# A change to a kernel

A Trainium2 kernel in raw Bass. Each change is traced through the code before it is run; then its result is given, and at the end why.

## The inputs

The reference program's inputs, by name, type and shape:

~~~text
L0_attn_x: float32 [4, 1024, 256]
L0_attn_w_attn: float32 [768, 256]
L0_attn_w_proj: float32 [256, 256]
L0_ffn_gate_w: float32 [8, 256]
L0_ffn_gate_b: float32 [8]
L0_ffn_expert_bias: float32 [8]
L0_ffn_w1: float32 [8, 256, 1024]
L0_ffn_b1: float32 [8, 1024]
L0_ffn_w2: float32 [8, 1024, 256]
L0_ffn_b2: float32 [8, 256]
~~~

## The kernel

This version passes the check below.

~~~python
from contextlib import ExitStack
import concourse.bass as bass
from concourse import mybir
F32 = mybir.dt.float32
F16 = mybir.dt.float16
BF16 = mybir.dt.bfloat16
I32 = mybir.dt.int32
ALU = mybir.AluOpType
ACT = mybir.ActivationFunctionType
X_AX = mybir.AxisListType.X
B, T, D = 4, 1024, 256
NT = B * T
NC = NT // 128
CPB = T // 128
H = 16
E = 8
F = 1024
NS = NT // 128 + E - 1
XSH = 10
C_ID, C_MASK, C_BD, C_HM, C_WT, C_SL, C_T, C_N = (0, 128, 256, 384, 392, 400, 439, 440)
D_RST, D_P, D_C32, D_N = (0, 256, 384, 416)
class Engine:
    def __init__(self, sem):
        self.sem, self.count, self.items, self.seen = sem, 0, [], {}
    def wait(self, *tokens):
        for t in tokens:
            if t is None:
                continue
            sem, v = t
            if self.seen.get(id(sem), 0) < v:
                self.seen[id(sem)] = v
                self.items.append(lambda e, sem=sem, v=v: e.wait_ge(sem, v))
    def do(self, fn, *tokens, sig=True):
        self.wait(*tokens)
        if sig:
            self.count += 1
            self.items.append(lambda e: fn(e).then_inc(self.sem, 1))
            return (self.sem, self.count)
        self.items.append(fn)
        return None
    def dma(self, fn, slot, *tokens):
        self.wait(*tokens)
        slot.count += 16
        self.items.append(lambda e: fn(e).then_inc(slot.sem, 16))
        return (slot.sem, slot.count)
    def run(self, e):
        for f in self.items:
            f(e)
class Slot:
    def __init__(self, sem):
        self.sem, self.count = sem, 0
def program(nc, x, wall, wp, gb, eb, w1, b1, w2, b2, cst, cst2, tri, out):
    ctx = ExitStack()
    with ctx:
        def sb(name, shape, dt):
            return ctx.enter_context(nc.sbuf_tensor(name, shape, dt))
        def sem(name):
            return ctx.enter_context(nc.semaphore(name))
        def slot(name):
            return Slot(sem(name))
        PS = [ctx.enter_context(nc.psum_tensor(f"ps{i}", [128, 512], F32)) for i in range(8)]
        W = sb("W", [128, E * 8192], F16)
        ST = sb("ST", [128, 4096], F32)
        CT = sb("CT", [128, C_N], F32)
        XR = [sb(f"XR{i}", [128, 512], F32) for i in range(3)]
        xT = sb("xT", [128, 2, 128], F32)
        WA = sb("WA", [128, 2, 776], F32)
        WP = sb("WP", [128, 2, 256], F32)
        QK = sb("QK", [128, 512], F32)
        VB = [sb(f"VB{i}", [128, 16 * 128], F32) for i in range(2)]
        qkT = sb("qkT", [128, 4, 128], F32)
        QM = sb("QM", [128, 16, 128], F32)
        SM = sb("SM", [128, 16, 128], F32)
        CU = sb("CU", [128, 2, 128], F32)
        PR = sb("PR", [128, 2, 128], F32)
        RC = sb("RC", [128, 256], F32)
        yT = sb("yT", [128, 2, 128], F32)
        SS = sb("SS", [128, 2, 128], F32)
        L = sb("L", [128, NC, E], F32)
        GBE = sb("GBE", [128, 2, E], F32)
        st6 = sb("st6", [128, 6], F32)
        mv = sb("mv", [128, 2], F32)
        rs = sb("rs", [128, 1], F32)
        nv = sb("nv", [128, 4], F32)
        nvi = sb("nvi", [128, 1], I32)
        tri16 = sb("tri16", [128, 128], BF16)
        one16 = sb("one16", [128, 128], BF16)
        id16 = sb("id16", [128, 128], F16)
        B1 = sb("B1", [128, E, 8], F32)
        B1S = sb("B1S", [128, E * 8], F32)
        MX = sb("MX", [128, E, 2], F32)
        MXA = sb("MXA", [128, E, 2], F32)
        BM = sb("BM", [128, E], F32)
        BMA = sb("BMA", [128, E], F32)
        ea = sb("ea", [128, E, 2], I32)
        eb1 = sb("eb1", [128, E], I32)
        Eh = sb("Eh", [128, E], I32)
        ti = sb("ti", [128, E, 4], I32)
        SC = sb("SC", [128, E, 4], I32)
        TA = sb("TA", [128, E], F32)
        TG = sb("TG", [128, E], F32)
        es = sb("es", [128, NS], I32)
        ids = sb("ids", [128, NS], I32)
        scr = nc.dram_tensor("scr", [NT, 512], F32, kind="Internal").ap()
        outr = out.rearrange("b t d -> (b t) d")
        xr = x.rearrange("b t d -> (b t) d")
        pe, ve, ac, po, sp = (Engine(sem(n)) for n in ("s_pe", "s_ve", "s_ac", "s_po", "s_sp"))
        def cc(a, n, p=128):
            return CT[0:p, a:a + n]
        k_ct, k_wa, k_wp, k_sm = slot("k_ct"), slot("k_wa"), slot("k_wp"), slot("k_sm")
        k_x = [slot(f"k_x{i}") for i in range(3)]
        k_st = slot("k_st")
        k_scr = [slot(f"k_scr{i}") for i in range(3)]
        def load_x(c):
            return sp.dma(lambda e: e.dma_start(XR[c % 3][:, 256:512], xr[c * 128:(c + 1) * 128, :]),
                          k_x[c % 3], *t_free.get(c, ()))
        t_free = {}
        t_x = {}
        t_x[0] = load_x(0)
        t_ct = sp.dma(lambda e: e.dma_start(CT[:, :], cst), k_ct)
        t_wa = sp.dma(lambda e: e.dma_start(WA[:, :, :], wall), k_wa)
        t_x[1] = load_x(1)
        t_gb = sp.dma(lambda e: e.dma_start(GBE[:, 0, :], gb), k_sm)
        t_eb = sp.dma(lambda e: e.dma_start(GBE[:, 1, :], eb), k_sm)
        t_b1 = sp.dma(lambda e: e.dma_start(B1[:, :, :], b1), k_sm)
        t_wp = sp.dma(lambda e: e.dma_start(WP[:, :, :], wp), k_wp)
        z0 = po.do(lambda e: e.memset(VB[0][:, :], 0.0))
        z1 = po.do(lambda e: e.memset(VB[1][:, :], 0.0))
        t_zv = [z0, z1]
        t_one = po.do(lambda e: e.memset(one16[:, :], 1.0))
        t_tr = sp.dma(lambda e: e.dma_start(QM[:, 0, :], tri), slot("k_tri"))
        t_tri = po.do(lambda e: e.tensor_copy(tri16[:, :], QM[:, 0, :]), t_tr)
        t_id16 = po.do(lambda e: e.tensor_copy(id16[:, :], cc(C_ID, 128)), t_ct)
        def load_w(ex, *tokens):
            a = sp.dma(lambda e: e.dma_start(ST[:, 0:2048], w1[ex]), k_st, *tokens)
            b = sp.dma(lambda e: e.dma_start(ST[:, 2048:4096], w2[ex]), k_st)
            return b
        t_st = load_w(0)
        tk = {}
        def g(what, c):
            return tk.get((what, c))
        def stage_norm(c):
            xb = XR[c % 3]
            a = ve.do(lambda e: e.bn_stats(st6[:, :], xb[:, 256:512]), t_x[c])
            a = ve.do(lambda e: e.bn_aggr(mv[:, :], st6[:, :]), a)
            a = ve.do(lambda e: e.tensor_scalar(nv[:, 0:1], mv[:, 1:2], 1e-5, None, ALU.add), a)
            a = ve.do(lambda e: e.tensor_scalar(nvi[:, 0:1], nv[:, 0:1].bitcast(I32), 1, None,
                                                ALU.logical_shift_right), a)
            a = ve.do(lambda e: e.tensor_scalar(rs[:, :].bitcast(I32), nvi[:, 0:1], -1.0, float(0x5f3759df),
                                                ALU.mult, ALU.add), a)
            for _ in range(3):
                a = po.do(lambda e: e.tensor_scalar(nv[:, 1:2], rs[:, :], rs[:, 0:1], nv[:, 0:1],
                                                    ALU.mult, ALU.mult), a)
                a = po.do(lambda e: e.tensor_scalar(nv[:, 2:3], nv[:, 1:2], -0.5, 1.5, ALU.mult, ALU.add), a)
                a = po.do(lambda e: e.tensor_tensor(rs[:, :], rs[:, :], nv[:, 2:3], ALU.mult), a)
            tk["rs", c] = a
        def stage_xn(c):
            xb = XR[c % 3]
            tk["xn", c] = ve.do(lambda e: e.tensor_scalar(
                xb[:, 0:256], xb[:, 256:512], mv[:, 0:1], rs[:, 0:1], ALU.subtract, ALU.mult),
                tk["rs", c])
        def pe_xt(c):
            for k in range(2):
                a = pe.do(lambda e, k=k: e.transpose(PS[7][:, k * 128:(k + 1) * 128],
                                                     XR[c % 3][:, k * 128:(k + 1) * 128], cc(C_ID, 128)),
                          g("xn", c), t_ct, g("res", c - 3), g("xT", c - 1), sig=(k == 1))
            tk["pxT", c] = a
            tk["xT", c] = ac.do(lambda e: e.activation(
                xT[:, :, :], PS[7][:, 0:256].rearrange("p (k n) -> p k n", k=2), ACT.Copy),
                a, g("pvg", c - 1))
        def pe_qk(c):
            for k in range(2):
                a = pe.do(lambda e, k=k: e.matmul(PS[0][:, :], xT[:, k, :], WA[:, k, 0:512],
                                                  start=(k == 0), stop=(k == 1)),
                          t_wa, g("xT", c), g("qk", c - 1), sig=(k == 1))
            tk["pqk", c] = a
            tk["re", c] = ac.do(lambda e: e.activation(QK[:, :], PS[0][:, :], ACT.Relu), a,
                                g("pqT", c - 1), g("pst", c - 1))
            tk["ex", c] = ac.do(lambda e: e.activation(PS[0][:, :], PS[0][:, :], ACT.Exp), tk["re", c])
            tk["qk", c] = ve.do(lambda e: e.scalar_tensor_tensor(
                QK[:, :], PS[0][:, :], 1.0, QK[:, :], ALU.min, ALU.add), tk["ex", c])
        def pe_vg(c):
            for k in range(2):
                a = pe.do(lambda e, k=k: e.matmul(PS[1][:, 0:264], xT[:, k, :], WA[:, k, 512:776],
                                                  start=(k == 0), stop=(k == 1)),
                          g("xT", c), g("lg", c - 1), sig=(k == 1))
            tk["pvg", c] = a
            vb = VB[c % 2]
            for q in range(2):
                dst = vb[:, q * 1024:(q + 1) * 1024]
                dst = bass_diag(dst)
                b = ve.do(lambda e, q=q, dst=dst: e.tensor_copy(
                    dst, PS[1][:, q * 128:(q + 1) * 128].rearrange("p (h e) -> p h e", h=8)),
                    a, t_zv[c % 2], g("ppv", c - 2), g("pst", c - 2))
            tk["v", c] = b
            tk["lg", c] = ve.do(lambda e: e.tensor_tensor(L[:, c, :], PS[1][:, 256:264], GBE[:, 0, :], ALU.add),
                                t_gb, t_b1)
        def bass_diag(ap):
            return ap.rearrange("p (h e) -> p h e", h=8)[:, :, 0:16]
        def pe_tr(c):
            for i in range(4):
                a = pe.do(lambda e, i=i: e.transpose(PS[2][:, i * 128:(i + 1) * 128],
                                                     QK[:, i * 128:(i + 1) * 128], cc(C_ID, 128)),
                          g("qk", c), g("qm0", c - 1), g("qkT", c - 1), sig=(i == 3))
            tk["pqT", c] = a
            tk["qkT", c] = ac.do(lambda e: e.activation(
                qkT[:, :, :], PS[2][:, :].rearrange("p (k n) -> p k n", k=4), ACT.Copy),
                a, g("ppv", c - 1), g("cum", c - 1), g("pr", c - 1))
            qa = qkT[:, 0:1, :].broadcast_to((128, 8, 128))
            hm = cc(C_HM, 8).rearrange("p (h o) -> p h o", o=1).broadcast_to((128, 8, 128))
            tk["qm0", c] = ve.do(lambda e: e.tensor_tensor(QM[:, 0:8, :], qa, hm, ALU.mult),
                                 tk["qkT", c], g("psc", c - 1), t_tri)
            for h in range(8):
                b = ac.do(lambda e, h=h: e.activation(QM[:, 8 + h, :], qkT[:, 1, :], ACT.Copy,
                                                      scale=cc(C_HM + h, 1)), tk["qkT", c], g("psc", c - 1),
                          sig=(h == 7))
            tk["qm1", c] = b
            for q in range(2):
                init = 0.0 if c % CPB == 0 else CL[:, q:q + 1]
                tk["cum", c] = ve.do(lambda e, q=q, init=init: e.tensor_tensor_scan(
                    CU[:, q, :], onef[:, :], qkT[:, 2 + q, :], init, ALU.mult, ALU.add),
                    t_onef, g("cl", c - 1), g("pr", c - 1))
            tk["cl", c] = ve.do(lambda e: e.tensor_copy(CL[:, :], CU[:, :, 127]), tk["cum", c])
            tk["pr", c] = po.do(lambda e: e.tensor_tensor(PR[:, :, :], CU[:, :, :], qkT[:, 0:2, :], ALU.mult),
                                tk["cum", c], tk["qkT", c], g("pden", c - 1))
        def pe_sc(c, i):
            bank = PS[3 + i % 2]
            gr = i // 2
            a = pe.do(lambda e: e.matmul(bank[:, :], qkT[:, 2 + gr, :],
                                         QM[:, 4 * i:4 * i + 4, :].rearrange("p h n -> p (h n)"),
                                         start=True, stop=True),
                      g("qkT", c), g("qm0", c) if gr == 0 else g("qm1", c), t_tri,
                      g("sm", (c, i - 2)) if i >= 2 else g("sm", (c - 1, i + 2)))
            if i == 3:
                tk["psc", c] = a
            msk = CT[:, C_MASK:C_MASK + 128].rearrange("p (o n) -> p o n", o=1).broadcast_to((128, 4, 128))
            tk["sm", (c, i)] = ve.do(lambda e: e.tensor_tensor(
                SM[:, 4 * i:4 * i + 4, :], bank[:, :].rearrange("p (h n) -> p h n", h=4), msk, ALU.mult),
                a, g("ppv", c - 1))
        def pe_pv(c, q):
            first = c % CPB == 0
            vb = VB[c % 2]
            dst = PS[5][:, q * 128:(q + 1) * 128]
            if not first:
                pe.do(lambda e: e.matmul(dst, SS[:, q, :], qkT[:, q, :], start=True, stop=False),
                      g("ss", c - 1), g("y", c - 1), sig=False)
            for h in range(8):
                hh = 8 * q + h
                a = pe.do(lambda e, h=h, hh=hh: e.matmul(
                    dst, vb[:, q * 1024 + h * 112:q * 1024 + h * 112 + 128], SM[:, hh, :],
                    start=(first and h == 0), stop=(h == 7)),
                    g("v", c), g("sm", (c, hh // 4)), g("y", c - 1), sig=(h == 7))
            if q == 1:
                tk["ppv", c] = a
        def pe_den(c):
            a = pe.do(lambda e: e.matmul(PS[5][:, 256:512], cc(C_BD, 128),
                                         PR[:, :, :].rearrange("p q n -> p (q n)"), start=True, stop=True),
                      g("pr", c), g("y", c - 1))
            tk["pden", c] = a
            b = ve.do(lambda e: e.tensor_scalar(RC[:, :], PS[5][:, 256:512], 1e-6, None, ALU.add),
                      a, g("ppv", c))
            b = ve.do(lambda e: e.reciprocal(RC[:, :], RC[:, :]), b)
            tk["y", c] = ve.do(lambda e: e.tensor_tensor(
                yT[:, :, :], PS[5][:, 0:256].rearrange("p (q n) -> p q n", q=2),
                RC[:, :].rearrange("p (q n) -> p q n", q=2), ALU.mult), b, g("ppr", c - 1))
        def pe_state(c):
            if c % CPB == CPB - 1:
                tk["pst", c] = g("ppv", c)
                return
            for q in range(2):
                vd = bass_diag(VB[c % 2][:, q * 1024:(q + 1) * 1024])
                a = pe.do(lambda e, q=q, vd=vd: e.matmul(
                    PS[6][:, q * 128:(q + 1) * 128], QK[:, 256 + q * 128:384 + q * 128], vd,
                    start=(c % CPB == 0 and q == 0), stop=True, skip_group_check=True),
                    g("v", c), g("qk", c), g("ss", c - 1), g("ss", c - 2), sig=(q == 1))
            tk["pst", c] = a
            tk["ss", c] = ve.do(lambda e: e.tensor_tensor(
                SS[:, :, :], PS[6][:, 0:256].rearrange("p (q n) -> p q n", q=2),
                cc(C_BD, 128).rearrange("p (q n) -> p q n", q=1).broadcast_to((128, 2, 128)), ALU.mult), a, g("ppv", c))
        def pe_proj(c):
            for q in range(2):
                a = pe.do(lambda e, q=q: e.matmul(PS[7][:, 256:512], yT[:, q, :], WP[:, q, :],
                                                  start=(q == 0), stop=(q == 1)),
                          t_wp, g("y", c), g("xT", c + 2), sig=(q == 1))
            tk["ppr", c] = a
            xb = XR[c % 3]
            tk["res", c] = ve.do(lambda e: e.tensor_tensor(xb[:, 256:512], xb[:, 256:512],
                                                           PS[7][:, 256:512], ALU.add), a)
            tk["st", c] = sp.dma(lambda e: e.dma_start(scr[c * 128:(c + 1) * 128, :], xb[:, :]),
                                 k_scr[c % 3], tk["res", c])
            t_free[c + 3] = (tk["st", c], g("pxT", c))
            if c + 3 < NC:
                t_x[c + 3] = load_x(c + 3)
        tw = {}
        def weights(c):
            nonlocal t_st
            ex, ph = c // 4, c % 4
            o = ex * 8192
            if ph == 0:
                for i in range(2):
                    a = ve.do(lambda e, i=i: e.tensor_reduce(MX[:, ex, i:i + 1], ST[:, i * 2048:(i + 1) * 2048],
                                                             X_AX, ALU.max, apply_absolute_value=True), t_st)
                tw["max"] = po.do(lambda e: e.partition_all_reduce(
                    MXA[:, ex, :], MX[:, ex, :], 128, bass.bass_isa.ReduceOp.max), a)
            if ph == 1:
                a = ve.do(lambda e: e.tensor_scalar(ea[:, ex, :], MXA[:, ex, :].bitcast(I32), 23, None,
                                                    ALU.logical_shift_right), tw["max"])
                a = ve.do(lambda e: e.tensor_scalar(ea[:, ex, :], ea[:, ex, :], 80, 240, ALU.max, ALU.min), a)
                b = ve.do(lambda e: e.scalar_tensor_tensor(
                    Eh[:, ex:ex + 1], ea[:, ex, 0:1], 9.0, eb1[:, ex:ex + 1], ALU.add, ALU.max), a, t_eb1)
                ve.do(lambda e: e.tensor_scalar(ti[:, ex, 0:2], ea[:, ex, :], -1.0, 268.0, ALU.mult, ALU.add))
                ve.do(lambda e: e.tensor_scalar(ti[:, ex, 2:3], Eh[:, ex:ex + 1], -1.0, 268.0,
                                                ALU.mult, ALU.add), b)
                a = ve.do(lambda e: e.scalar_tensor_tensor(
                    TAi[:, ex, 0:1], ea[:, ex, 0:1], 117.0, Eh[:, ex:ex + 1], ALU.add, ALU.subtract))
                a = ve.do(lambda e: e.scalar_tensor_tensor(
                    TAi[:, ex, 1:2], ea[:, ex, 1:2], -155.0, Eh[:, ex:ex + 1], ALU.add, ALU.add))
                a = ve.do(lambda e: e.tensor_scalar(TAi[:, ex, :], TAi[:, ex, :], 1, 254, ALU.max, ALU.min), a)
                ve.do(lambda e: e.tensor_scalar(SC[:, ex, 0:3], ti[:, ex, 0:3], 23, None,
                                                ALU.logical_shift_left), a)
                a = ve.do(lambda e: e.tensor_scalar(TAs[:, ex, :], TAi[:, ex, :], 23, None,
                                                    ALU.logical_shift_left), a)
                tw["sc"] = ve.do(lambda e: e.tensor_scalar(
                    B1S[:, ex * 8:(ex + 1) * 8], B1[:, ex, :], SC[:, ex, 2:3].bitcast(F32), None, ALU.mult), a)
            if ph in (1, 2):
                i = ph - 1
                src = ST[:, i * 2048:(i + 1) * 2048]
                s = SC[:, ex, i:i + 1].bitcast(F32)
                hi = W[:, o + i * 4096:o + i * 4096 + 2048]
                lo = W[:, o + i * 4096 + 2048:o + i * 4096 + 4096]
                a = ac.do(lambda e: e.activation(hi, src, ACT.Copy, scale=s), tw["sc"])
                a = ve.do(lambda e: e.scalar_tensor_tensor(lo, src, s, hi, ALU.mult, ALU.subtract), a)
                tw["w", ex] = a
            if ph == 2 and ex + 1 < E:
                t_st = load_w(ex + 1, tw["w", ex])
        onef = sb("onef", [128, 128], F32)
        CL = sb("CL", [128, 2], F32)
        TAi = sb("TAi", [128, E, 2], I32)
        TAs = sb("TAs", [128, E, 2], I32)
        t_onef = po.do(lambda e: e.memset(onef[:, :], 1.0))
        a = ve.do(lambda e: e.tensor_reduce(BM[:, :], B1[:, :, :], X_AX, ALU.max, apply_absolute_value=True), t_b1)
        a = po.do(lambda e: e.partition_all_reduce(BMA[:, :], BM[:, :], 128, bass.bass_isa.ReduceOp.max), a)
        a = ve.do(lambda e: e.tensor_scalar(eb1[:, :], BMA[:, :].bitcast(I32), 23, None,
                                            ALU.logical_shift_right), a)
        a = ve.do(lambda e: e.tensor_scalar(eb1[:, :], eb1[:, :], 80, 240, ALU.max, ALU.min), a)
        t_eb1 = ve.do(lambda e: e.tensor_scalar(eb1[:, :], eb1[:, :], 1.0, None, ALU.add), a)
        stage_norm(0)
        stage_xn(0)
        pe_xt(0)
        pe_qk(0)
        pe_vg(0)
        pe_tr(0)
        stage_norm(1)
        stage_xn(1)
        t_x[2] = load_x(2)
        for c in range(NC):
            nxt = c + 1 < NC
            pe_sc(c, 0)
            pe_sc(c, 1)
            if nxt:
                pe_xt(c + 1)
            if c > 0:
                pe_proj(c - 1)
            pe_sc(c, 2)
            pe_state(c) if False else None
            if c + 2 < NC:
                stage_norm(c + 2)
            pe_sc(c, 3)
            pe_pv(c, 0)
            pe_pv(c, 1)
            pe_state(c)
            if nxt:
                pe_qk(c + 1)
            pe_den(c)
            if c + 2 < NC:
                stage_xn(c + 2)
            if nxt:
                pe_vg(c + 1)
                pe_tr(c + 1)
            weights(c)
        pe_proj(NC - 1)
        VA = VB[0]
        R1 = VA[:, 0:256].rearrange("p (c e) -> p c e", e=E)
        R2 = VA[:, 256:512].rearrange("p (c e) -> p c e", e=E)
        O32 = VA[:, 512:768].rearrange("p (c e) -> p c e", e=E)
        TT = VA[:, 768:1024].rearrange("p (e c) -> p e c", e=E)
        PI = VA[:, 1024:1280].rearrange("p (e c) -> p e c", e=E)
        M1 = VA[:, 1280:1312]
        M2 = VA[:, 1312:1344]
        POS = VA[:, 1344:1376]
        POSI = VA[:, 1376:1408].bitcast(I32)
        SLI = VA[:, 1408:1440].bitcast(I32)
        PLI = VA[:, 1440:1472].bitcast(I32)
        NSI = VA[:, 1472:1480].bitcast(I32)
        NSF = VA[:, 1480:1488]
        CSF = VA[:, 1488:1496]
        BAS = VA[:, 1496:1504]
        O16 = VA[:, 1504:1632].bitcast(BF16)
        GE = VB[1][:, 0:NS * 8].rearrange("p (s e) -> p s e", e=8)
        ESF = VB[1][:, 320:320 + NS]
        IDF = VB[1][:, 384:384 + NS]
        EQS = VB[1][:, 512:512 + 32 * NS // 2].bitcast(BF16).rearrange("p (c s) -> p c s", c=32)
        AO = SM[:, :, :].rearrange("p h n -> p (h n)").bitcast(BF16).rearrange("p (c n) -> p c n", c=32)
        BO = QM[:, :, :].rearrange("p h n -> p (h n)").bitcast(BF16)[:, 0:32 * 2 * NS].rearrange(
            "p (c s) -> p c s", c=32)
        wt = cc(C_WT, 8).rearrange("p (o e) -> p o e", o=1).broadcast_to((128, NC, E))
        def bc(ap, n):
            return ap.rearrange("p (c o) -> p c o", o=1).broadcast_to((128, ap.shape[1], n))
        def bm(ap, n):
            return ap.rearrange("p (o c) -> p o c", o=1).broadcast_to((128, n, ap.shape[1]))
        LC = VA[:, 1632:2048]
        t_lc = sp.dma(lambda e: e.dma_start(LC, cst2), slot("k_lc"), g("ppv", NC - 2), g("pst", NC - 2))
        fence = (g("ppv", NC - 1), g("y", NC - 1), g("lg", NC - 1), g("pst", NC - 1))
        a = ve.do(lambda e: e.tensor_tensor(R1, L[:, :, :], bm(GBE[:, 1, :], NC), ALU.add), *fence)
        a = ve.do(lambda e: e.tensor_reduce(M1, R1, X_AX, ALU.max), a)
        a = ve.do(lambda e: e.tensor_tensor(R2, R1, bc(M1, E), ALU.is_equal), a)
        a = ve.do(lambda e: e.tensor_tensor(R2, R2, wt, ALU.mult), a)
        a = ve.do(lambda e: e.tensor_reduce(M2, R2, X_AX, ALU.max), a)
        a = ve.do(lambda e: e.tensor_tensor(O32, bc(M2, E), wt, ALU.is_equal), a)
        a = ve.do(lambda e: e.tensor_copy(O16, VA[:, 512:768]), a)
        pe.do(lambda e: e.matmul(PS[0][:, 0:256], tri16[:, :], O16, start=True, stop=True), a, t_tri, sig=False)
        b = pe.do(lambda e: e.matmul(PS[0][:, 256:512], one16[:, :], O16, start=True, stop=True), t_one)
        a = ve.do(lambda e: e.tensor_copy(TT, PS[0][:, 256:512].rearrange("p (c e) -> p e c", e=E)), b)
        a = ve.do(lambda e: e.tensor_tensor_scan(VA[:, 1024:1280], LC[:, D_RST:D_RST + 256], VA[:, 768:1024], 0.0,
                                                 ALU.mult, ALU.add), a, t_lc)
        a = ve.do(lambda e: e.tensor_scalar(NSI, PI[:, :, NC - 1], 127.0, None, ALU.add), a)
        a = ve.do(lambda e: e.tensor_scalar(NSI, NSI, 7, None, ALU.logical_shift_right), a)
        a = ve.do(lambda e: e.tensor_copy(NSF, NSI), a)
        a = ve.do(lambda e: e.tensor_tensor_scan(CSF, onef[:, 0:8], NSF, 0.0, ALU.mult, ALU.add), a)
        a = ve.do(lambda e: e.tensor_tensor(BAS, CSF, NSF, ALU.subtract), a)
        a = ve.do(lambda e: e.tensor_scalar(BAS, BAS, 128.0, None, ALU.mult), a)
        b = ve.do(lambda e: e.tensor_tensor(GE, bc(cc(C_SL, NS), 8), bm(CSF, NS), ALU.is_ge), a)
        b = ve.do(lambda e: e.tensor_reduce(ESF, GE[:, :, 0:7], X_AX, ALU.add), b)
        t_es = ve.do(lambda e: e.tensor_copy(es[:, :], ESF), b)
        a = ve.do(lambda e: e.tensor_tensor(PI, PI, TT, ALU.subtract))
        a = ve.do(lambda e: e.tensor_tensor(PI, PI, bc(BAS, NC), ALU.add), a)
        a = ve.do(lambda e: e.tensor_tensor(R1, PS[0][:, 0:256].rearrange("p (c e) -> p c e", e=E),
                                            VA[:, 1024:1280].rearrange("p (e c) -> p c e", e=E), ALU.add), a)
        a = ve.do(lambda e: e.tensor_tensor(R1, R1, O32, ALU.mult), a)
        a = ve.do(lambda e: e.tensor_reduce(POS, R1, X_AX, ALU.add), a)
        a = ve.do(lambda e: e.tensor_copy(POSI, POS), a)
        ve.do(lambda e: e.tensor_scalar(SLI, POSI, 7, None, ALU.logical_shift_right), a)
        a = ve.do(lambda e: e.tensor_scalar(PLI, POSI, 127, None, ALU.bitwise_and), a)
        a = ve.do(lambda e: e.tensor_copy(M1, SLI), a)
        a = ve.do(lambda e: e.tensor_copy(M2, PLI), a)
        a = ve.do(lambda e: e.tensor_tensor(EQS, bm(cc(C_SL, NS), NC), bc(M1, NS), ALU.is_equal), a)
        a1 = ve.do(lambda e: e.tensor_tensor(AO, bm(LC[:, D_P:D_P + 128], NC), bc(M2, 128), ALU.is_equal),
                   g("psc", NC - 1))
        ve.do(lambda e: e.tensor_scalar(BO[:, :, 0:NS], EQS, cc(C_T, 1), None, ALU.mult), a)
        a = ve.do(lambda e: e.tensor_tensor(BO[:, :, NS:2 * NS], EQS, bc(LC[:, D_C32:D_C32 + 32], NS), ALU.mult), a)
        for c in range(NC):
            b = pe.do(lambda e, c=c: e.matmul(PS[1][:, 0:2 * NS], AO[:, c, :], BO[:, c, :],
                                              start=(c == 0), stop=(c == NC - 1)), a, sig=(c == NC - 1))
        a = ve.do(lambda e: e.tensor_scalar(IDF, PS[1][:, NS:2 * NS], 128.0, 4096.0, ALU.mult, ALU.add), b)
        a = ve.do(lambda e: e.tensor_tensor(IDF, IDF, PS[1][:, 0:NS], ALU.add), a)
        t_ids = ve.do(lambda e: e.tensor_copy(ids[:, :], IDF), a)
        NG = 3
        Qf = QM[:, :, :].rearrange("p h n -> p (h n)")
        Sf = SM[:, :, :].rearrange("p h n -> p (h n)")
        XG = [Qf[:, i * 512:(i + 1) * 512] for i in range(3)]
        X16 = [Sf[:, i * 256:(i + 1) * 256].bitcast(F16) for i in range(2)]
        XT16 = [Sf[:, 512 + i * 256:768 + i * 256].bitcast(F16) for i in range(2)]
        OUT = [Sf[:, 1024 + i * 256:1280 + i * 256] for i in range(3)]
        RB = [VB[1][:, i * 256:(i + 1) * 256] for i in range(3)]
        H32 = [ST[:, i * 1024:(i + 1) * 1024] for i in range(2)]
        HH = [ST[:, 2048 + i * 512:2560 + i * 512].bitcast(F16) for i in range(2)]
        HL = [ST[:, 3072 + i * 512:3584 + i * 512].bitcast(F16) for i in range(2)]
        B2 = VB[0]
        k_b2 = slot("k_b2")
        k_g = [slot(f"k_g{i}") for i in range(3)]
        k_o = [slot(f"k_o{i}") for i in range(3)]
        t_b2 = sp.dma(lambda e: e.dma_start(B2[:, :], b2), k_b2, t_ids)
        t_z = []
        for i in range(3):
            t_z.append(ve.do(lambda e, i=i: e.memset(XG[i], 0.0), b))
        t_w = tw["w", E - 1]
        reg = {}
        scr_done = tuple(g("st", c) for c in range(NC - 3, NC))
        def gather(s):
            tk["g", s] = po.dma(lambda e: e.indirect_dma_start(
                XG[s % NG], None, scr, bass.IndirectOffsetOnAxis(ids[:, s:s + 1], 0),
                bounds_check=NT - 1, oob_is_err=False), k_g[s % NG],
                t_ids, t_z[s % NG], *scr_done, g("xs", s - NG), g("rb", s - NG))
        def split_x(s):
            xg, x16 = XG[s % NG], X16[s % 2]
            a = ac.do(lambda e: e.activation(x16[:, 0:256], xg[:, 0:256], ACT.Copy, scale=float(2 ** XSH)),
                      g("g", s), g("ptx", s - 2))
            tk["xs", s] = ve.do(lambda e: e.scalar_tensor_tensor(
                x16[:, 256:512], xg[:, 0:256], float(2 ** XSH), x16[:, 0:256], ALU.mult, ALU.subtract), a)
            def addb(e):
                r = e.value_load(es[0:1, s:s + 1], min_val=0, max_val=E - 1)
                reg["ve"] = r
                return e.tensor_tensor(RB[s % 3], xg[:, 256:512], B2[:, bass.ds(r * 256, 256)], ALU.add)
            tk["rb", s] = ve.do(addb, t_b2, t_es, g("g", s), g("o", s - 3))
        def pe_tx(s):
            pt = PS[6][:, 0:256].bitcast(F16)
            for i in range(4):
                a = pe.do(lambda e, i=i: e.transpose(pt[:, i * 128:(i + 1) * 128],
                                                     X16[s % 2][:, i * 128:(i + 1) * 128], id16[:, :]),
                          t_id16, g("xs", s), g("tx", s - 1), sig=(i == 3))
            tk["ptx", s] = a
            tk["tx", s] = ac.do(lambda e: e.activation(XT16[s % 2], pt, ACT.Copy), a, g("pg1", s - 2))
        def pe_g1(s):
            xt = XT16[s % 2]
            def first(e):
                r = e.value_load(es[0:1, s:s + 1], min_val=0, max_val=E - 1)
                reg["pe", s] = r * 8192
            pe.wait(t_es)
            pe.items.append(first)
            ac.wait(t_es)
            def loada(e):
                reg["ac", s] = e.value_load(es[0:1, s:s + 1], min_val=0, max_val=E - 1)
            ac.items.append(loada)
            for f in range(8):
                bank = PS[2 * (s % 2) + f // 4]
                dst = bank[:, (f % 4) * 128:(f % 4 + 1) * 128]
                n = 0
                for k in range(2):
                    for wl, xl in ((0, 0), (0, 1), (1, 0)):
                        n += 1
                        off = wl * 2048 + k * 1024 + f * 128
                        a = pe.do(lambda e, off=off, xl=xl, k=k, n=n, dst=dst: e.matmul(
                            dst, W[:, bass.ds(reg["pe", s] + off, 128)],
                            xt[:, xl * 256 + k * 128:xl * 256 + (k + 1) * 128], start=(n == 1), stop=(n == 6)),
                            g("tx", s), t_w, g("hr", (s - 2, 7)) if f // 4 else g("hr", (s - 2, 3)),
                            sig=(n == 6 and f % 4 == 3))
                if f % 4 == 3:
                    for ff in range(f - 3, f + 1):
                        src = bank[:, (ff % 4) * 128:(ff % 4 + 1) * 128]
                        tk["hr", (s, ff)] = ac.do(lambda e, ff=ff, src=src: e.activation(
                            H32[s % 2][:, ff * 128:(ff + 1) * 128], src, ACT.Relu,
                            bias=B1S[:, bass.ds(reg["ac", s] * 8 + ff, 1)],
                            scale=TAs[:, :, 0][:, bass.ds(reg["ac", s], 1)].bitcast(F32)),
                            a, g("hl", (s - 2, f // 4)), sig=(ff % 4 == 3))
                    q = f // 4
                    sl = slice(q * 512, (q + 1) * 512)
                    t = ve.do(lambda e, sl=sl: e.tensor_copy(HH[s % 2][:, sl], H32[s % 2][:, sl]),
                              tk["hr", (s, f)], g("pg2", s - 2))
                    tk["hl", (s, q)] = ve.do(lambda e, sl=sl: e.tensor_tensor(
                        HL[s % 2][:, sl], H32[s % 2][:, sl], HH[s % 2][:, sl], ALU.subtract), t)
            tk["pg1", s] = a
        def pe_g2(s):
            bank = PS[4 + s % 2]
            n = 0
            for f in range(8):
                for hl, wl in ((0, 0), (0, 1), (1, 0)):
                    n += 1
                    off = 4096 + wl * 2048 + f * 256
                    src = (HL if hl else HH)[s % 2][:, f * 128:(f + 1) * 128]
                    a = pe.do(lambda e, off=off, src=src, n=n: e.matmul(
                        bank[:, 0:256], src, W[:, bass.ds(reg["pe", s] + off, 256)],
                        start=(n == 1), stop=(n == 24)),
                        g("hl", (s, f // 4)), g("o", s - 2), sig=(n == 24))
            tk["pg2", s] = a
            def last(e):
                r = e.value_load(es[0:1, s:s + 1], min_val=0, max_val=E - 1)
                return e.scalar_tensor_tensor(
                    OUT[s % 3], bank[:, 0:256], TAs[:, :, 1][:, bass.ds(r, 1)].bitcast(F32), RB[s % 3],
                    ALU.mult, ALU.add)
            tk["o", s] = ve.do(last, a, g("rb", s), g("sc", s - 3))
            tk["sc", s] = po.dma(lambda e: e.indirect_dma_start(
                outr, bass.IndirectOffsetOnAxis(ids[:, s:s + 1], 0), OUT[s % 3], None,
                bounds_check=NT - 1, oob_is_err=False), k_o[s % 3], tk["o", s])
        gather(0)
        gather(1)
        split_x(0)
        pe_tx(0)
        gather(2)
        pe_g1(0)
        split_x(1)
        pe_tx(1)
        for s in range(NS):
            if s + 1 < NS:
                pe_g1(s + 1)
            if s + 3 < NS:
                gather(s + 3)
            if s + 2 < NS:
                split_x(s + 2)
                pe_tx(s + 2)
            pe_g2(s)
        po.wait(*(g("sc", s) for s in range(NS - 3, NS)))
        block = ctx.enter_context(nc.Block())
        block.tensor(pe.run)
        block.vector(ve.run)
        block.scalar(ac.run)
        block.gpsimd(po.run)
        block.sync(sp.run)
def kernel(**inputs):
    import numpy as np
    import concourse.bacc as _bacc
    from concourse import mybir as _mybir
    from concourse.bass_utils import run_bass_kernel_spmd as _run
    p = "L0_ffn_"
    x = np.ascontiguousarray(inputs["L0_attn_x"])
    wall = np.concatenate([inputs["L0_attn_w_attn"], inputs[p + "gate_w"]], 0)
    wall = np.ascontiguousarray(wall.T.reshape(2, 128, 776).transpose(1, 0, 2))
    wp = np.ascontiguousarray(np.asarray(inputs["L0_attn_w_proj"]).T.reshape(2, 128, 256).transpose(1, 0, 2))
    gb = np.ascontiguousarray(np.broadcast_to(np.asarray(inputs[p + "gate_b"])[None], (128, E)))
    eb = np.ascontiguousarray(np.broadcast_to(np.asarray(inputs[p + "expert_bias"])[None], (128, E)))
    w1 = np.ascontiguousarray(np.asarray(inputs[p + "w1"]).reshape(E, 2, 128, F).transpose(0, 2, 1, 3)
                              .reshape(E, 128, 2048))
    w2 = np.ascontiguousarray(np.asarray(inputs[p + "w2"]).reshape(E, 8, 128, D).transpose(0, 2, 1, 3)
                              .reshape(E, 128, 2048))
    b1 = np.ascontiguousarray(np.asarray(inputs[p + "b1"]).reshape(E, 8, 128).transpose(2, 0, 1))
    b2 = np.ascontiguousarray(np.broadcast_to(np.asarray(inputs[p + "b2"]).reshape(1, E * D), (128, E * D)))
    i = np.arange(128)
    cst = np.zeros((128, C_N), np.float32)
    cst[:, C_ID:C_ID + 128] = np.eye(128)
    cst[:, C_MASK:C_MASK + 128] = i[None, :] >= i[:, None]
    bd = (i[:, None] // 16) == (i[None, :] // 16)
    cst[:, C_BD:C_BD + 128] = bd
    cst[:, C_HM:C_HM + 8] = (i[:, None] // 16) == np.arange(8)[None]
    cst[:, C_WT:C_WT + 8] = 8 - np.arange(8)[None]
    cst[:, C_SL:C_SL + NS] = np.arange(NS)[None]
    cst2 = np.zeros((128, D_N), np.float32)
    cst2[:, D_P:D_P + 128] = i[None]
    cst2[:, D_C32:D_C32 + 32] = np.arange(32)[None] - 32
    cst2[:, D_RST:D_RST + 256] = (np.arange(256) % 32 != 0)[None]
    tri = (i[:, None] < i[None, :]).astype(np.float32)
    cst[:, C_T] = i
    nc = _bacc.Bacc("TRN2", target_bir_lowering=False, num_devices=1)
    arrays, args = {}, []
    for name, a in (("x", x), ("wall", wall), ("wp", wp), ("gb", gb), ("eb", eb), ("w1", w1), ("b1", b1),
                    ("w2", w2), ("b2", b2), ("cst", cst), ("cst2", cst2), ("tri", tri)):
        arrays[f"in_{name}"] = a
        args.append(nc.dram_tensor(f"in_{name}", a.shape, _mybir.dt.from_np(a.dtype), kind="ExternalInput").ap())
    args.append(nc.dram_tensor("out_0", (B, T, D), _mybir.dt.float32, kind="ExternalOutput").ap())
    program(nc, *args)
    r = _run(nc, [arrays], core_ids=[0])
    return r.results[0]["out_0"]
~~~

## The check

Each version is built for the chip and then run in the instruction-level simulator with its race detector on. The run must end, and the outputs must be finite and agree with the reference within bounds. A version can fail by a data race, a semaphore race, a deadlock, NaN or inf, wrong values, a read of memory that it has not written, or a refusal by the build. The simulator fills memory that was never written with NaN and refuses most reads of bytes that still belong to an earlier tile. The race detector takes semaphore waits and drains, with what follows from them, as order. Queue order serves between TensorE's matmuls and transposes, except in the row-tile case below; on another engine it does not order a compute instruction's write after an earlier compute instruction's read, whatever the distance. It also counts as data races, when nothing orders them, two engines on one PSUM bank and 32-partition quadrant, reads included; two matmuls from different row tiles of one tiling mode into one bank and quadrant; and two Pool instructions in which different Q7 cores both read or both write the same 16 partitions, the cores being counted from each operand's start partition. A wait on an engine's compute instruction covers its earlier compute instructions. Most reads of SBUF or PSUM bytes last written under another tensor's name are refused, padding included.

## Change 1, to the kernel above

~~~diff
--- before.py
+++ after.py
@@ -163,7 +163,7 @@
             for k in range(2):
                 a = pe.do(lambda e, k=k: e.transpose(PS[7][:, k * 128:(k + 1) * 128],
                                                      XR[c % 3][:, k * 128:(k + 1) * 128], cc(C_ID, 128)),
-                          g("xn", c), t_ct, g("res", c - 3), g("xT", c - 1), sig=(k == 1))
+                          g("xn", c), t_ct, g("res", c - 2), g("xT", c - 1), sig=(k == 1))
             tk["pxT", c] = a
             tk["xT", c] = ac.do(lambda e: e.activation(
                 xT[:, :, :], PS[7][:, 0:256].rearrange("p (k n) -> p k n", k=2), ACT.Copy),
@@ -265,7 +265,6 @@
                 RC[:, :].rearrange("p (q n) -> p q n", q=2), ALU.mult), b, g("ppr", c - 1))
         def pe_state(c):
             if c % CPB == CPB - 1:
-                tk["pst", c] = g("ppv", c)
                 return
             for q in range(2):
                 vd = bass_diag(VB[c % 2][:, q * 1024:(q + 1) * 1024])
@@ -274,6 +273,10 @@
                     start=(c % CPB == 0 and q == 0), stop=True, skip_group_check=True),
                     g("v", c), g("qk", c), g("ss", c - 1), g("ss", c - 2), sig=(q == 1))
             tk["pst", c] = a
+        def ss_copy(c):
+            if c % CPB == CPB - 1:
+                return
+            a = g("pst", c)
             tk["ss", c] = ve.do(lambda e: e.tensor_tensor(
                 SS[:, :, :], PS[6][:, 0:256].rearrange("p (q n) -> p q n", q=2),
                 cc(C_BD, 128).rearrange("p (q n) -> p q n", q=1).broadcast_to((128, 2, 128)), ALU.mult), a, g("ppv", c))
@@ -281,7 +284,7 @@
             for q in range(2):
                 a = pe.do(lambda e, q=q: e.matmul(PS[7][:, 256:512], yT[:, q, :], WP[:, q, :],
                                                   start=(q == 0), stop=(q == 1)),
-                          t_wp, g("y", c), g("xT", c + 2), sig=(q == 1))
+                          t_wp, g("y", c), g("xT", c + 1), sig=(q == 1))
             tk["ppr", c] = a
             xb = XR[c % 3]
             tk["res", c] = ve.do(lambda e: e.tensor_tensor(xb[:, 256:512], xb[:, 256:512],
@@ -355,28 +358,29 @@
         t_x[2] = load_x(2)
         for c in range(NC):
             nxt = c + 1 < NC
+            if nxt and c > 0:
+                stage_xn(c + 1)
             pe_sc(c, 0)
             pe_sc(c, 1)
-            if nxt:
-                pe_xt(c + 1)
             if c > 0:
                 pe_proj(c - 1)
             pe_sc(c, 2)
-            pe_state(c) if False else None
+            pe_sc(c, 3)
+            pe_state(c)
+            if nxt:
+                pe_xt(c + 1)
+            pe_pv(c, 0)
+            if nxt:
+                pe_qk(c + 1)
+            pe_pv(c, 1)
+            ss_copy(c)
+            if nxt:
+                pe_tr(c + 1)
+            pe_den(c)
+            if nxt:
+                pe_vg(c + 1)
             if c + 2 < NC:
                 stage_norm(c + 2)
-            pe_sc(c, 3)
-            pe_pv(c, 0)
-            pe_pv(c, 1)
-            pe_state(c)
-            if nxt:
-                pe_qk(c + 1)
-            pe_den(c)
-            if c + 2 < NC:
-                stage_xn(c + 2)
-            if nxt:
-                pe_vg(c + 1)
-                pe_tr(c + 1)
             weights(c)
         pe_proj(NC - 1)
         VA = VB[0]
@@ -563,21 +567,22 @@
                 bounds_check=NT - 1, oob_is_err=False), k_o[s % 3], tk["o", s])
         gather(0)
         gather(1)
+        gather(2)
         split_x(0)
         pe_tx(0)
-        gather(2)
+        split_x(1)
         pe_g1(0)
-        split_x(1)
         pe_tx(1)
         for s in range(NS):
+            if s + 2 < NS:
+                split_x(s + 2)
             if s + 1 < NS:
                 pe_g1(s + 1)
+            pe_g2(s)
+            if s + 2 < NS:
+                pe_tx(s + 2)
             if s + 3 < NS:
                 gather(s + 3)
-            if s + 2 < NS:
-                split_x(s + 2)
-                pe_tx(s + 2)
-            pe_g2(s)
         po.wait(*(g("sc", s) for s in range(NS - 3, NS)))
         block = ctx.enter_context(nc.Block())
         block.tensor(pe.run)
~~~

### Trace

1. Hunks in diff order.
 - `pe_xt`: the wait `g("res", c - 3)` becomes `g("res", c - 2)` (PS[7]).
 - `pe_state`: the last chunk of a batch no longer records `pst`.
 - `ss_copy` is split out of `pe_state` (SS, PS[6]).
 - `pe_proj`: `g("xT", c + 2)` becomes `g("xT", c + 1)` (PS[7]).
 - Main loop: new order of stages (XR, mv/rs, PS[0..7], QK, qkT, QM, CU, PR, VB, SS).
 - Expert prologue and loop: gather, split_x, pe_tx, pe_g1 and pe_g2 move (XG, X16, XT16, RB, PS[0..6]). There is no new tensor.

2. A rule of this code governs the rest. `g(what, c)` is `tk.get(...)`, evaluated while the Python builds the lists. A token not yet recorded gives None, and `wait` skips None. Each moved call must therefore come after the calls that record its tokens.

3. PS[7]. In trip c, `pe_proj(c - 1)` now precedes `pe_xt(c + 1)`. Does proj(0) in trip 1 meet ScalarE's read of PS[7]? It waits on xT(1), recorded in trip 0. `pe_xt(2)` then waits on res(0), recorded by proj(0) in the same trip. In a middle trip, c=10, proj(9) waits on xT(10) and pe_xt(11) waits on res(9). At the end, proj(31) asks for xT(32), which is None. xT(31) was already waited on by pe_qk(31), and res(30) precedes y(31) on VectorE, which proj(31) waits on. The bank is guarded.

4. Norm stages. `stage_norm(c + 2)` is the last of the chunk stages in trip c, and `stage_xn(c + 1)` opens trip c. Trip 0 runs norm(2) with t_x[2] from the prologue, and trip 1 opens with xn(2). Could `bn_aggr` of norm(3) overwrite mv while xn(2) reads it? `bn_aggr` waits on the token of its `bn_stats`, a later s_ve count than xn(2), so the wait covers it. rs is written by VectorE later still. Pool's earlier use of rs is covered because xn waited on `tk["rs", c]`. load_x(c+2) is issued inside proj(c-1), before norm(c+2), and waits on st(c-1) and pxT(c-1). This closes.

5. State. `pe_state(c)` now precedes `pe_pv`. Does pv(c) see a state that already contains chunk c? It reads SS, not PS[6]. SS is rewritten by `ss_copy(c)`, which is built after `pe_pv(c, 1)` and waits on ppv(c). state(c) waits on ss(c-1), so the VectorE read of PS[6] is done. At c=8, ss(7) is None, but ss(6) is waited on. The accumulation is unchanged.

6. Missing pst at c = 7, 15, 23, 31. `re` at c=8 waits on pqT(7). QK of chunk 7 has no state matmul, so the transposes are its last TensorE readers. `v` at c=9 waits on ppv(7). In the fence, ppv(31) covers VB. pst(30), used by the `t_lc` load, is still recorded. This closes.

7. `pe_qk(c + 1)` sits between the two pv groups. It uses PS[0] while pv uses PS[5], and each pv group is closed by `stop=(h == 7)`. `re` waits on pqT(c) and pst(c), both already recorded. The write of QK is ordered.

8. `pe_tr(c + 1)` now comes after `ss_copy(c)` and before `pe_den(c)`. Its tokens at c=0, that is pe_tr(1):
 - qk(1) was recorded by pe_qk(1) just before.
 - qm0(0) and qkT(0) come from the prologue.
 - ppv(0) was recorded by pe_pv(0, 1); cum(0) and pr(0) come from the prologue.
 - psc(0) was recorded at i=3.
 - `g("pden", c - 1)` in the Pool multiply is pden(0). `pe_den(0)` has not been called, so this is None.

9. Does the lost token matter? PR is one buffer, `PR = sb("PR", [128, 2, 128], F32)`. Pool's pr(1) executes `e.tensor_tensor(PR[:, :, :], CU[:, :, :], qkT[:, 0:2, :], ALU.mult)` with only cum(1) and qkT(1) as live waits. `pe_den(0)`, built next, reads `PR[:, :, :]` as its moving operand for chunk 0. It waits on pr(0), and y(-1) is None. So den(0) reads PR while pr(1) overwrites it for chunk 1.

10. Could something else order them? For read before write, Pool would need to know that den(0) finished. qkT(1) waits on pqT(1), the fourth transpose, which stands before den(0) in TensorE's list. The TensorE counts reached through ppv(0) and psc(0) are also earlier. cum(1) on VectorE stands behind qm0(1)'s wait on qkT(1), and waits on t_onef, cl(0) and pr(0). The VectorE ops that wait on pden(0), the RC `tensor_scalar` and what follows, are built after cum(1). Pool's own earlier items (norm(1), the memsets, the bias reduction) wait on nothing from den(0). For write before read, den(0) waits only for pr(0), not pr(1). Neither direction is ordered.

11. Other trips. At c=10, pe_tr(11) asks for pden(10), which is again None. An older pden(9) stands before den(10) in TensorE's list, so it cannot stand in. The last occurrence is trip 30: pe_tr(31) against den(30). Trip 31 has no pe_tr. The unordered pair thus recurs in 31 trips. In time, den(c) directly follows the transposes with its waits probably met, while Pool must pass through ScalarE and VectorE first. The read may usually win and the numbers may come out right, but the race detector needs waits, and TensorE queue order does not bind Pool.

12. Neighbours in the same stage. CU: cum(c+1) waits on pr(c), so Pool's read is finished. QM: qm0 and qm1 wait on psc(c). qkT: ScalarE's rewrite waits on ppv(c), cum(c) and pr(c), and its own earlier qm1 read is covered because sc(c,2) waited on qm1(c). PS[2] waits on qkT(c). `pe_vg(c + 1)` waits on lg(c), and its VB write waits on ppv(c-1) and pst(c-1), both recorded. `ac` rewrites xT after pvg(c), which still follows pqk(c).

13. Expert loop, s=0 and a middle s. split_x(s+2) finds g(s+2), ptx(s) and, for RB, o(s-1) recorded. pe_g1(s+1) finds tx(s+1), hr(s-1,·) and pg2(s-1). pe_g2(s) uses reg["pe", s], set earlier. pe_tx(s+2) finds pg1(s). gather(s+3) finds xs(s) and rb(s). At s=38 the guards drop the prefetches and g2(38) remains. Every wait points to an earlier-built instruction, so no cycle forms.

14. Weighing. The bank and state reorderings hold, and no deadlock or build refusal appears. The one fault is the vanished pden wait: Pool's write of PR for chunk c+1 is unordered with TensorE's read of PR for chunk c, beginning at c=0. Wrong values would require the write to win in time, which is only possible, while the missing order exists on every schedule. The forecast is a data race on PR.

Verdict before the run: it fails with a data race (chance of passing: 3 in 100).

### Result

The version failed with a data race.

~~~text
RaceCondition: Single-core race (core 0)
WRITE(PR) without proper synchronization with prior op READ(PR) which is PE instruction #41, but this WRITE is only synchronized with PE instructions through #40.
Prior Instruction I-108 :  PE Matmult wait:S[s_po]>=17 out=[dt.float32@ps5_set+256:[[512, 128], [1, 256]]] in=[dt.float32@PR_set:[[256, 128], [1, 256]], dt.float32@CT_set+256:[[440, 128], [1, 128]]] start_tensor_calc=True stop_tensor_calc=True tile_size=(128, 128) tile_position=(0, 0)  update:S[s_pe]++1
Current Instruction I-23612 :  PL TensorTensor wait:S[s_ac]>=9 out=[dt.float32@PR_set:[[256, 128], [1, 256]]] in=[dt.float32@CU_set:[[256, 128], [1, 256]], dt.float32@qkT_set:[[512, 128], [1, 256]]] op=AluOpType.mult  update:S[s_po]++1
~~~

## Trying a fix

Steps 8 to 11 found it: PE instruction #41 is den(0), reading PR; I-23612 is pr(1), writing it, synchronized only through #40, the last transpose of `pe_tr(1)`. The repair must record pden(c) before `pe_tr(c + 1)` asks for it; calling `pe_den(c)` first does so.

~~~diff
--- before.py
+++ after.py
@@ -375,8 +375,7 @@
             pe_pv(c, 1)
             ss_copy(c)
+            pe_den(c)
             if nxt:
                 pe_tr(c + 1)
-            pe_den(c)
-            if nxt:
                 pe_vg(c + 1)
             if c + 2 < NC:
~~~

Pool's pr(c + 1) now waits on pden(c), so its write of PR follows the read. den(c) needs only pr(c) and y(c - 1), and y(c) needs ppr(c - 1), all built earlier, so no cycle forms. PS[5] and RC keep their waits through y(c). The new order of the chunk stages and the expert loop survives. A second fault hidden behind the first in later trips or the expert loop is the remaining risk, judged small. Chance of passing: 87 in 100.

The patched version passed the check.

The pass confirms that calling `pe_den(c)` before `pe_tr(c + 1)` removes the reported race in the simulator; the patched version was not run on a chip. This cures the fault: the Pool multiply now waits for the matmul that reads `PR`. The patch gives up the change's placement of the transposes ahead of the denominator matmul and keeps the rest. The word "must" in the try is too strong for `pe_tr` as a whole: by reading alone, building only the Pool multiply after `pe_den(c)` would also give it the token and keep the transposes first. That was not run. No hunk was tested alone, so none is proven by itself.

## Why change 1 failed

The case is decided by the code's build-time lookup, `tk.get((what, c))`, together with the check's demand for waits. In the original loop `pe_den(c)` stood before `pe_tr(c + 1)`, so the token that guards the single buffer `PR` existed whenever a chunk after the first asked for it. Chunk 0 has no earlier reader of `PR`.

The Trainium skill's "The Big Picture" calls unsynchronised access by parallel engines a real hazard, so the missing order exists on a chip too. Corrupted values were not shown by a run.

The trace in hindsight. The forecast of a data race on `PR` was right. Step 8 decided it, and steps 9 and 10 excluded every other order; these three hold. Remarks in steps 7, 12 and 13 are false as worded, though harmless. Step 7 calls pst(c) recorded when pe_qk(c + 1) asks for it, but it is None at c = 7, 15 and 23; those chunks have no state matmul, so pqT(c) suffices. Step 13 names s = 0 and speaks of o(s-1), hr(s-1,·) and pg2(s-1) as found, but at s = 0 none of them exists, and there is no earlier expert tile to wait for. In step 12, for the VB write of chunk c + 1 it calls ppv(c-1) and pst(c-1) both recorded, but pst(c-1) is None when c - 1 is 7, 15 or 23, and at c = 0 neither token exists. Those three chunks have no state matmul, so ppv(c-1) suffices, as step 6 found. The count of 31 trips in step 11 holds, for trips 0 to 30. Its remark that the read may usually win rests on a timing guess that no run tested. The pass of the patched version supports the closures in steps 3 to 7, 12 and 13 for the simulator only. It showed no second fault.

To carry over. When stages are reordered in a builder that looks tokens up while it builds and skips missing ones, check each call whose place against a recording call has changed. For a compute instruction, every token it asks for must be already recorded, or the access that the token stands for must not exist or must be ordered by another wait or an explicit drain, or, between TensorE's matmuls and transposes (the row-tile case apart), by queue order. Look above all at the reader's token that guards a single buffer such as `PR`.
